# Graph attention layers, batch-normalised MLP, graph convolutions and windowed LSTMs

A Trainium2 kernel in Tile, and a series of changes to it. Each change is traced through the code, then its result is given.

The kernel works through 8192 node rows in sixteen blocks; for each block `layer0` applies dense attention, `layer1_scores` and `layer1_values` apply edge attention, and the result is stored to `x2_dram` and propagated into `A`. A second phase passes `A` through two linear layers with batch statistics kept per block. The last phase takes eight groups: `gcn` fills `H`, `lstm` rewrites `H` in place for window lengths 1 to 4, and `final` transposes, normalises and stores it. TensorE forms products and transposes in PSUM, ScalarE and VectorE evacuate them, and GpSimd scales the layer norms. Tiles come from pools with a fixed number of slots per tag, and Tile derives the waits for their data from the order in which the code accesses the tiles.

## The inputs

The reference program's inputs, by name, type and shape:

~~~text
x: float32 [128, 64, 256]
adj: float32 [64, 64]
L0_gnn_W: float32 [256, 256]
L0_gnn_a: float32 [512, 1]
L1_gnn_W_lin: float32 [256, 256]
L1_gnn_W_val: float32 [256, 256]
L1_gnn_a: float32 [4, 64]
L1_gnn_W_out: float32 [256, 256]
L1_gnn_src: int32 [512]
L1_gnn_dst: int32 [512]
L2_gnn_W1: float32 [512, 256]
L2_gnn_b1: float32 [512]
L2_gnn_g1: float32 [512]
L2_gnn_be1: float32 [512]
L2_gnn_W2: float32 [256, 512]
L2_gnn_b2: float32 [256]
L2_gnn_g2: float32 [256]
L2_gnn_be2: float32 [256]
L3_gnn_Wg0: float32 [256, 256]
L3_gnn_bg0: float32 [256]
L3_gnn_Wg1: float32 [256, 256]
L3_gnn_bg1: float32 [256]
L3_gnn_Wih: float32 [4, 1024, 256]
L3_gnn_Whh: float32 [4, 1024, 256]
L3_gnn_bih: float32 [4, 1024]
L3_gnn_bhh: float32 [4, 1024]
~~~

## The kernel

This version passes the check below.

~~~python
from contextlib import ExitStack
import concourse.bass as bass
import concourse.tile as tile
from concourse import mybir
from concourse.masks import make_identity
from concourse._compat import with_exitstack
F32 = mybir.dt.float32
I32 = mybir.dt.int32
AF = mybir.ActivationFunctionType
OP = mybir.AluOpType
AX = mybir.AxisListType
PSUM = bass.MemoryType.PSUM
DRAM = bass.MemoryType.DRAM
P = 128
NB = 128
N = 64
D = 256
KD = D // P
HEADS = 4
E = 512
EC = E // P
DH = 512
NQ = 16
PQ = 4
QT = 512
BH = 8 * HEADS
SKIP = 4
NEG = -1.0e30
LN_EPS = 1e-5
SLOPE = 0.2
@with_exitstack
def kernel_body(ctx: ExitStack, tc: tile.TileContext, i, out):
    nc = tc.nc
    const = ctx.enter_context(tc.tile_pool(name="const", bufs=1))
    small = ctx.enter_context(tc.tile_pool(name="small", bufs=4))
    main = ctx.enter_context(tc.tile_pool(name="main", bufs=1))
    dram = ctx.enter_context(tc.tile_pool(name="dram", bufs=1, space=DRAM))
    A = main.tile([P, NQ, 2 * QT], F32, name="A")
    x2_dram = [dram.tile([P, PQ * D], F32, name=f"x2_dram{q}") for q in range(NQ)]
    ident = const.tile([P, P], F32, name="ident")
    make_identity(nc, ident)
    mhalf = const.tile([P, 8], F32, name="mhalf")
    nc.vector.memset(mhalf, -0.5)
    def vec(name, src, n):
        t = const.tile([P, n], F32, name=name)
        nc.sync.dma_start(t, src.rearrange("(c p) -> p c", p=P))
        return t
    def bcast(pool, name, src):
        t = pool.tile([P, src.shape[0]], F32, name=name)
        nc.sync.dma_start(t, src.partition_broadcast(P))
        return t
    def weights(pool, name, src, engine=None, cols=None):
        src = src.rearrange("(k p) c -> p k c", p=P)
        t = pool.tile([P, src.shape[1], src.shape[2]], F32, name=name)
        (engine or nc.sync).dma_start(t, src)
        return t
    def rsqrt(dst, var, n):
        nc.vector.tensor_scalar_add(dst, var, LN_EPS)
        nc.gpsimd.tensor_tensor(dst, dst, mhalf[:, :n], OP.pow)
    def layernorm(dst, src, n, engine):
        st = small.tile([P, n, 6], F32, name=f"ln_st{n}")
        mv = small.tile([P, n, 2], F32, name=f"ln_mv{n}")
        rs = small.tile([P, n], F32, name=f"ln_rs{n}")
        for r in range(n):
            nc.vector.bn_stats(st[:, r, :], src[:, r, :])
            nc.vector.bn_aggr(mv[:, r, :], st[:, r, :])
        rsqrt(rs, mv[:, :, 1], n)
        for r in range(n):
            engine.tensor_scalar(dst[:, r, :], src[:, r, :], mv[:, r, 0:1], rs[:, r:r + 1],
                                 op0=OP.subtract, op1=OP.mult)
    bd = const.tile([P, P], F32, name="bd")
    nc.vector.memset(bd, 0.0)
    for s in range(2):
        nc.sync.dma_start(bd[s * N:(s + 1) * N, s * N:(s + 1) * N], i["adj"])
    bdT = const.tile([P, P], F32, name="bdT")
    x_view = i["x"].rearrange("(q c p) d -> q p c d", c=PQ, p=P)
    with ExitStack() as ph:
        wa = ph.enter_context(tc.tile_pool(name="wa", bufs=1))
        xp = ph.enter_context(tc.tile_pool(name="xp", bufs=2))
        xin = {}
        def load_x(q):
            xin[q] = xp.tile([P, PQ, D], F32, name="xin")
            nc.sync.dma_start(xin[q], x_view[q])
        load_x(0)
        w0 = weights(wa, "w0", i["L0_gnn_W"])
        load_x(1)
        wqv = wa.tile([P, KD, 2 * D], F32, name="wqv")
        nc.scalar.dma_start(wqv[:, :, :D], i["W_linT"].rearrange("(k p) c -> p k c", p=P))
        nc.scalar.dma_start(wqv[:, :, D:], i["W_valT"].rearrange("(k p) c -> p k c", p=P))
        wout = weights(wa, "wout", i["W_outT"], nc.scalar)
        wa1 = wa.tile([P, KD, P], F32, name="wa1")
        wa2 = wa.tile([P, KD, P], F32, name="wa2")
        wa4 = wa.tile([P, KD, HEADS], F32, name="wa4")
        mask = wa.tile([P, P], F32, name="mask")
        aht = wa.tile([P, P], F32, name="aht")
        apad = wa.tile([P, KD, 2 * BH - HEADS], F32, name="apad")
        gath = wa.tile([P, E], F32, name="gath")
        s_src = wa.tile([P, EC, N], F32, name="s_src")
        s_dst = wa.tile([P, EC, N], F32, name="s_dst")
        same = wa.tile([P, EC, E], F32, name="same")
        lb = wa.tile([P, E], F32, name="lb")
        seg = wa.tile([P, E + 1], F32, name="seg")
        with tc.tile_pool(name="setup", bufs=1) as su, tc.tile_pool(
            name="setup_ps", bufs=1, space=PSUM
        ) as sp:
            aL0 = bcast(su, "aL0", i["L0_gnn_a"])
            tmp = su.tile([P, KD, D], F32, name="tmp")
            col = su.tile([P, KD], F32, name="col")
            for n, dst in enumerate((wa1, wa2)):
                nc.vector.tensor_mul(tmp, w0, aL0[:, None, n * D:(n + 1) * D].to_broadcast([P, KD, D]))
                nc.vector.reduce_sum(col, tmp, axis=AX.X)
                nc.vector.tensor_copy(dst, col[:, :, None].to_broadcast([P, KD, P]))
            nc.vector.tensor_scalar(mask, bd, 0.0, NEG, op0=OP.is_equal, op1=OP.mult)
            aL1 = bcast(su, "aL1", i["L1_gnn_a"].rearrange("h d -> (h d)"))
            tmp2 = su.tile([P, KD, D], F32, name="tmp2")
            nc.vector.tensor_mul(tmp2, wqv[:, :, :D], aL1[:, None, :].to_broadcast([P, KD, D]))
            for k in range(KD):
                nc.vector.reduce_sum(wa4[:, k, :], tmp2[:, k, :].rearrange("p (h d) -> p h d", h=HEADS),
                                     axis=AX.X)
            nc.vector.memset(apad, 0.0)
            for h in range(HEADS):
                r0, c0 = (h % 2) * 64, BH - HEADS + h
                nc.sync.dma_start(apad[r0:r0 + 64, h // 2, c0:c0 + 1], i["L1_gnn_a"][h][:, None])
            nc.vector.tensor_scalar_mul(apad, apad, 1.0 - SLOPE)
            row_i = su.tile([P, 2, E], I32, name="row_i")
            col_i = su.tile([P, EC, 2], I32, name="col_i")
            for n, e in enumerate(("L1_gnn_src", "L1_gnn_dst")):
                nc.sync.dma_start(row_i[:, n, :], i[e].partition_broadcast(P))
                nc.sync.dma_start(col_i[:, :, n], i[e].rearrange("(c p) -> p c", p=P))
            col_f = su.tile([P, EC, 2], F32, name="col_f")
            nc.vector.tensor_copy(col_f, col_i)
            iota_e = su.tile([P, E], F32, name="iota_e")
            nc.gpsimd.iota(iota_e, pattern=[[1, E]], base=0, channel_multiplier=0,
                           allow_small_or_imprecise_dtypes=True)
            iota_c = su.tile([P, EC], F32, name="iota_c")
            nc.gpsimd.iota(iota_c, pattern=[[P, EC]], base=0, channel_multiplier=1,
                           allow_small_or_imprecise_dtypes=True)
            node = su.tile([P, 1], F32, name="node")
            for s in range(2):
                nc.gpsimd.iota(node[s * N:(s + 1) * N, :], pattern=[[0, 1]], base=0, channel_multiplier=1,
                               allow_small_or_imprecise_dtypes=True)
            key_r = su.tile([P, E], F32, name="key_r")
            key_c = su.tile([P, EC], F32, name="key_c")
            nc.vector.tensor_copy(key_r, row_i[:, 0, :])
            nc.vector.scalar_tensor_tensor(key_r, key_r, float(E), iota_e, op0=OP.mult, op1=OP.add)
            nc.vector.scalar_tensor_tensor(key_c, col_f[:, :, 0], float(E), iota_c, op0=OP.mult, op1=OP.add)
            rank = su.tile([P, EC], F32, name="rank")
            less = su.tile([P, E], F32, name="less")
            perm = su.tile([P, EC, E], F32, name="perm")
            for c in range(EC):
                nc.vector.tensor_scalar(less, key_r, key_c[:, c:c + 1], 0.0, op0=OP.is_lt, op1=OP.add,
                                        accum_out=rank[:, c:c + 1])
                nc.vector.tensor_scalar(perm[:, c, :], iota_e, rank[:, c:c + 1], None, op0=OP.is_equal)
            wide = su.tile([P, EC, 2, P], F32, name="wide")
            nc.vector.tensor_copy(wide, col_f[:, :, :, None].to_broadcast([P, EC, 2, P]))
            ends = su.tile([P, 2, E], F32, name="ends")
            for n in range(2):
                pe = sp.tile([P, E], F32, name="pe", bufs=2)
                for c in range(EC):
                    nc.tensor.matmul(pe, wide[:, c, n, :], perm[:, c, :], start=c == 0, stop=c == EC - 1)
                nc.vector.tensor_copy(ends[:, n, :], pe)
            pcol = sp.tile([P, EC, 2], F32, name="pcol")
            for r in range(EC):
                for c in range(EC):
                    nc.tensor.matmul(pcol[:, r, :], perm[:, c, r * P:(r + 1) * P], col_f[:, c, :],
                                     start=c == 0, stop=c == EC - 1)
            cols = su.tile([P, EC, 2], F32, name="cols")
            nc.vector.tensor_copy(cols, pcol)
            ohT = su.tile([P, 2, E], F32, name="ohT")
            nc.vector.tensor_scalar(ohT, ends, node, None, op0=OP.is_equal)
            nc.vector.tensor_add(gath, ohT[:, 0, :], ohT[:, 1, :])
            for c in range(EC):
                for n, dst in enumerate((s_src, s_dst)):
                    nc.vector.tensor_scalar(dst[:, c, :], iota_e[:, :N], cols[:, c, n:n + 1], None,
                                            op0=OP.is_equal)
                nc.vector.tensor_scalar(same[:, c, :], ends[:, 0, :], cols[:, c, 0:1], None, op0=OP.is_equal)
            nc.vector.memset(seg, 0.0)
            nc.vector.tensor_tensor(seg[:, 1:E], ends[:, 0, 1:], ends[:, 0, :E - 1], OP.not_equal)
            nc.vector.tensor_scalar_mul(seg[:, 1:E], seg[:, 1:E], NEG)
            ones = su.tile([P, P], F32, name="ones")
            nc.vector.memset(ones, 1.0)
            eps8 = su.tile([P, 1], F32, name="eps8")
            nc.vector.memset(eps8, 1e-8)
            pa = sp.tile([P, E], F32, name="pe", bufs=2)
            nc.tensor.matmul(pa[:N, :], bd[:N, :N], ohT[:N, 0, :], start=True, stop=True)
            sel = su.tile([N, E], F32, name="sel")
            nc.vector.tensor_mul(sel, pa[:N, :], ohT[:N, 1, :])
            pl = sp.tile([P, E], F32, name="pe", bufs=2)
            nc.tensor.matmul(pl, ones[:N, :], sel, start=True, stop=True)
            nc.scalar.activation(lb, pl, AF.Ln, bias=eps8)
            an = su.tile([P, P], F32, name="an")
            nc.vector.tensor_add(an, bd, ident)
            deg = su.tile([P, 4], F32, name="deg")
            nc.vector.reduce_sum(deg[:, 0:1], an, axis=AX.X)
            dg = su.tile([P, P], F32, name="dg")
            nc.vector.tensor_mul(dg, an, ident)
            nc.vector.reduce_sum(deg[:, 1:2], dg, axis=AX.X)
            pd = sp.tile([P, P], F32, name="pd", bufs=2)
            nc.tensor.matmul(pd[:, 0:1], an, ones[:, 0:1], start=True, stop=True)
            nc.vector.tensor_add(deg[:, 2:3], deg[:, 0:1], pd[:, 0:1])
            nc.vector.tensor_sub(deg[:, 2:3], deg[:, 2:3], deg[:, 1:2])
            nc.gpsimd.tensor_tensor(deg[:, 3:4], deg[:, 2:3], mhalf[:, 0:1], OP.pow)
            dd = su.tile([P, P], F32, name="dd")
            nc.vector.tensor_scalar_mul(dd, ident, deg[:, 3:4])
            ph_ = sp.tile([P, P], F32, name="pd", bufs=2)
            nc.tensor.matmul(ph_, an, dd, start=True, stop=True)
            nc.vector.tensor_scalar_mul(aht, ph_, deg[:, 3:4])
            pt = sp.tile([P, P], F32, name="pd", bufs=2)
            nc.tensor.transpose(pt, bd, ident)
            nc.vector.tensor_copy(bdT, pt)
        work = ph.enter_context(tc.tile_pool(name="work", bufs=2))
        ps = ph.enter_context(tc.tile_pool(name="ps", bufs=1, space=PSUM))
        def bank(shape, name="m", bufs=4):
            return ps.tile([P] + shape, F32, name=name, bufs=bufs)
        def transposed(src):
            t = work.tile([P, KD, QT], F32, name="tT")
            for k in range(KD):
                p_ = bank([PQ, P])
                for c in range(PQ):
                    nc.tensor.transpose(p_[:, c, :], src[:, c, k * P:(k + 1) * P], ident)
                nc.scalar.activation(t[:, k, :], p_.rearrange("p c t -> p (c t)"), AF.Copy)
            return t
        x1s, vs, ats = {}, {}, {}
        def layer0(q):
            x = xin.pop(q)
            xT = transposed(x)
            wh = work.tile([P, PQ, D], F32, name="wh", bufs=1)
            for c2 in range(2):
                p_ = bank([2, D])
                for c in range(2):
                    t0 = (2 * c2 + c) * P
                    for k in range(KD):
                        nc.tensor.matmul(p_[:, c, :], xT[:, k, t0:t0 + P], w0[:, k, :],
                                         start=k == 0, stop=k == KD - 1)
                nc.scalar.activation(wh[:, 2 * c2:2 * c2 + 2, :], p_, AF.Copy)
            sc = bank([PQ, P])
            for k in range(KD):
                nc.tensor.matmul(sc.rearrange("p c t -> p (c t)"), wa2[:, k, :], xT[:, k, :],
                                 start=k == 0, stop=False)
            for c in range(PQ):
                for k in range(KD):
                    nc.tensor.matmul(sc[:, c, :], xT[:, k, c * P:(c + 1) * P], wa1[:, k, :], start=False,
                                     stop=c == PQ - 1 and k == KD - 1)
            lr = work.tile([P, PQ, P], F32, name="lr", bufs=1)
            nc.scalar.activation(lr, sc, AF.Copy, scale=SLOPE)
            e = work.tile([P, PQ, P], F32, name="e0")
            nc.vector.tensor_max(e, sc, lr)
            nc.vector.tensor_add(e, e, mask[:, None, :].to_broadcast([P, PQ, P]))
            mx = small.tile([P, PQ], F32, name="mx")
            nc.vector.tensor_reduce(mx, e, AX.X, OP.max, negate=True)
            sm = small.tile([P, PQ], F32, name="sm")
            for c in range(PQ):
                nc.scalar.activation(e[:, c, :], e[:, c, :], AF.Exp, bias=mx[:, c:c + 1],
                                     accum_out=sm[:, c:c + 1])
            ri = small.tile([P, PQ], F32, name="ri")
            nc.vector.reciprocal(ri, sm)
            p_ = bank([PQ, P])
            for c in range(PQ):
                nc.tensor.transpose(p_[:, c, :], e[:, c, :], ident)
            eT = work.tile([P, PQ, P], F32, name="eT")
            nc.scalar.activation(eT, p_, AF.Copy)
            for c2 in range(2):
                p_ = bank([2, D])
                for c in range(2):
                    g = 2 * c2 + c
                    nc.tensor.matmul(p_[:, c, :], eT[:, g, :], wh[:, g, :], start=True, stop=True)
                for c in range(2):
                    g = 2 * c2 + c
                    nc.vector.scalar_tensor_tensor(x[:, g, :], p_[:, c, :], ri[:, g:g + 1], x[:, g, :],
                                                   op0=OP.mult, op1=OP.add)
            x1 = work.tile([P, PQ, D], F32, name="x1", bufs=3)
            layernorm(x1, x, PQ, nc.gpsimd)
            x1s[q] = x1
            if q + 2 < NQ:
                load_x(q + 2)
        def layer1_scores(q):
            x1T = transposed(x1s[q])
            qs = work.tile([P, PQ, D], F32, name="qs")
            v = work.tile([P, PQ, D], F32, name="v", bufs=3)
            vs[q] = v
            pS = bank([PQ, HEADS])
            for c in range(PQ):
                p_ = bank([2 * D])
                for k in range(KD):
                    nc.tensor.matmul(p_, x1T[:, k, c * P:(c + 1) * P], wqv[:, k, :],
                                     start=k == 0, stop=k == KD - 1)
                nc.scalar.activation(qs[:, c, :], p_[:, :D], AF.Copy)
                nc.vector.tensor_copy(v[:, c, :], p_[:, D:])
                for k in range(KD):
                    nc.tensor.matmul(pS[:, c, :], x1T[:, k, c * P:(c + 1) * P], wa4[:, k, :],
                                     start=k == 0, stop=k == KD - 1)
            spad = work.tile([P, PQ, 2, HEADS], F32, name="spad")
            nc.gpsimd.memset(spad, 0.0)
            for s in range(2):
                r = slice(s * N, (s + 1) * N)
                nc.scalar.activation(spad[r, :, s, :], pS[r], AF.Copy, scale=SLOPE)
            pe = bank([E], name="e", bufs=1)
            pend = []
            def reduce_heads(b, rl):
                for k in range(KD):
                    c0 = BH - HEADS - HEADS * b
                    nc.tensor.matmul(pe[:BH, :], apad[:, k, c0:c0 + BH], rl[k], start=b == 0 and k == 0,
                                     stop=False)
            for b in range(8):
                c, s = divmod(b, 2)
                r = slice(s * N, (s + 1) * N)
                rl = []
                for k in range(KD):
                    z = bank([E], name="z", bufs=2)
                    nc.tensor.matmul(z, qs[r, c, k * P:(k + 1) * P], gath[r, :], start=True, stop=True)
                    t = work.tile([P, E], F32, name="rl", bufs=4)
                    if k == 0:
                        nc.scalar.activation(t, z, AF.Relu)
                    else:
                        nc.vector.tensor_scalar_max(t, z, 0.0)
                    rl.append(t)
                pend.append((b, rl))
                if len(pend) > 1:
                    reduce_heads(*pend.pop(0))
            reduce_heads(*pend.pop(0))
            nc.tensor.matmul(pe[:BH, :], spad.rearrange("p c s h -> p (c s h)"), gath, start=False, stop=True)
            e = work.tile([BH, E], F32, name="e1", bufs=1)
            nc.vector.tensor_add(e, pe[:BH, :], lb[:BH, :])
            up = work.tile([BH, E], F32, name="up", bufs=1)
            dn = work.tile([BH, E], F32, name="dn", bufs=1)
            nc.vector.tensor_tensor_scan(up, seg[:BH, :E], e, NEG, OP.add, OP.max)
            nc.vector.tensor_tensor_scan(dn[:, ::-1], seg[:BH, 1:][:, ::-1], e[:, ::-1], NEG, OP.add, OP.max)
            nc.vector.tensor_max(up, up, dn)
            nc.vector.tensor_sub(e, e, up)
            nc.scalar.activation(e, e, AF.Exp)
            p_ = bank([EC, BH])
            for c in range(EC):
                nc.tensor.transpose(p_[:, c, :], e[:, c * P:(c + 1) * P], ident[:BH, :BH])
            at = work.tile([P, EC, BH], F32, name="at")
            nc.scalar.activation(at, p_, AF.Copy)
            p_ = bank([EC, BH])
            for c in range(EC):
                for cc in range(EC):
                    nc.tensor.matmul(p_[:, c, :], same[:, cc, c * P:(c + 1) * P], at[:, cc, :],
                                     start=cc == 0, stop=cc == EC - 1)
            rd = work.tile([P, EC, BH], F32, name="rd")
            nc.vector.reciprocal(rd, p_)
            nc.vector.tensor_mul(at, at, rd)
            ats[q] = at
        def layer1_values(q):
            x1, v, at = x1s.pop(q), vs.pop(q), ats.pop(q)
            pY = [bank([KD, PQ, N]) for _ in range(2)]
            for half in range(2):
                pA = bank([2, HEADS * N], name="pA", bufs=1)
                for c in range(EC):
                    pr = work.tile([P, 2, 2, HEADS * N], F32, name="pr", bufs=3)
                    eng = nc.gpsimd if c == EC - 1 else nc.vector
                    eng.tensor_tensor(
                        pr.rearrange("p c s (h n) -> p (c s h) n", h=HEADS),
                        s_src[:, c, None, :].to_broadcast([P, 16, N]),
                        at[:, c, half * 16:half * 16 + 16, None].to_broadcast([P, 16, N]),
                        OP.mult)
                    for s in range(2):
                        nc.tensor.matmul(pA[s * N:(s + 1) * N, :, :], s_dst[:, c, :], pr[:, :, s, :],
                                         start=c == 0, stop=c == EC - 1)
                am = work.tile([P, 2, HEADS * N], F32, name="am")
                nc.scalar.activation(am, pA, AF.Copy)
                for c in range(2):
                    g = 2 * half + c
                    for h in range(HEADS):
                        for s in range(2):
                            r = slice(s * N, (s + 1) * N)
                            r0 = (h % 2) * 64
                            nc.tensor.matmul(pY[s][r0:r0 + 64, h // 2, g, :], v[r, g, h * 64:(h + 1) * 64],
                                             am[r, c, h * N:(h + 1) * N], start=True, stop=True)
            yT = work.tile([P, KD, PQ, 2, N], F32, name="yT", bufs=1)
            for s in range(2):
                nc.scalar.activation(yT[:, :, :, s, :], pY[s], AF.Copy)
            for c2 in range(2):
                p_ = bank([2, D])
                for c in range(2):
                    for k in range(KD):
                        nc.tensor.matmul(p_[:, c, :], yT[:, k, 2 * c2 + c].rearrange("p s n -> p (s n)"),
                                         wout[:, k, :], start=k == 0, stop=k == KD - 1)
                xs = x1[:, 2 * c2:2 * c2 + 2, :]
                nc.vector.tensor_add(xs, p_, xs)
            x2 = work.tile([P, PQ, D], F32, name="x2")
            layernorm(x2, x1, PQ, nc.gpsimd)
            nc.sync.dma_start(x2_dram[q], x2.rearrange("p c d -> p (c d)"))
            for k in range(KD):
                p_ = bank([PQ, P])
                for c in range(PQ):
                    nc.tensor.matmul(p_[:, c, :], x2[:, c, k * P:(k + 1) * P], aht, start=True, stop=True)
                nc.scalar.activation(A[:, q, k * QT:(k + 1) * QT], p_.rearrange("p c t -> p (c t)"), AF.Copy)
        layer0(0)
        layer1_scores(0)
        for q in range(NQ):
            if q + 1 < NQ:
                layer0(q + 1)
                layer1_scores(q + 1)
            layer1_values(q)
    wd = ctx.enter_context(tc.tile_pool(name="wd", bufs=1))
    g4 = 4 * D
    wg = [weights(wd, f"wg{n}", i[f"L3_gnn_Wg{n}"]) for n in range(2)]
    bg = [bcast(wd, f"bg{n}", i[f"L3_gnn_bg{n}"]) for n in range(2)]
    wih, whh = {}, {}
    wih[1] = wd.tile([P, KD, 3 * D], F32, name="wih1")
    v1 = i["WihT"][0].rearrange("(k p) c -> p k c", p=P)
    bias = wd.tile([P, SKIP, 8], F32, name="bias")
    bias2 = wd.tile([P, SKIP, 8], F32, name="bias2")
    with ExitStack() as ph:
        wb = ph.enter_context(tc.tile_pool(name="wb", bufs=1))
        work = ph.enter_context(tc.tile_pool(name="work2", bufs=2))
        ps = ph.enter_context(tc.tile_pool(name="ps2", bufs=4, space=PSUM))
        w1 = weights(wb, "w1", i["W1T"])
        w2 = weights(wb, "w2", i["W2T"])
        nc.scalar.dma_start(wih[1][:, :, :D], v1[:, :, :D])
        nc.scalar.dma_start(wih[1][:, :, D:], v1[:, :, 2 * D:])
        wih[2] = weights(wd, "wih2", i["WihT"][1], nc.scalar)
        whh[2] = weights(wd, "whh2", i["WhhT"][1], nc.scalar)
        nc.sync.dma_start(bias, i["L3_gnn_bih"].rearrange("s (m p) -> p s m", p=P))
        nc.sync.dma_start(bias2, i["L3_gnn_bhh"].rearrange("s (m p) -> p s m", p=P))
        nc.vector.tensor_add(bias, bias, bias2)
        M1, M2 = DH // P, D // P
        b1, g1, be1 = (vec(n, i[f"L2_gnn_{n}"], M1) for n in ("b1", "g1", "be1"))
        b2, g2, be2 = (vec(n, i[f"L2_gnn_{n}"], M2) for n in ("b2", "g2", "be2"))
        Z = wb.tile([P, NQ, 2 * QT], F32, name="Z")
        st1 = wb.tile([P, M1, NQ, 6], F32, name="st1")
        st2 = wb.tile([P, M2, NQ, 6], F32, name="st2")
        sc1, sh1 = (wb.tile([P, M1], F32, name=n) for n in ("sc1", "sh1"))
        sc2, sh2 = (const.tile([P, M2], F32, name=n) for n in ("sc2", "sh2"))
        def batchnorm(scale, shift, st, gamma, beta, m):
            mv = wb.tile([P, m, 2], F32, name=f"bn_mv{m}")
            for r in range(m):
                nc.vector.bn_aggr(mv[:, r, :], st[:, r, :, :].rearrange("p q s -> p (q s)"))
            rsqrt(scale, mv[:, :, 1], m)
            nc.vector.tensor_mul(scale, scale, gamma)
            nc.vector.tensor_mul(shift, mv[:, :, 0], scale)
            nc.vector.tensor_sub(shift, beta, shift)
        def hidden(q, m):
            t = A if m < 2 else Z
            return t[:, q, (m % 2) * QT:(m % 2 + 1) * QT]
        for q in range(NQ):
            pz = []
            for m in range(M1):
                p_ = ps.tile([P, QT], F32, name="pz", bufs=8)
                for k in range(KD):
                    nc.tensor.matmul(p_, w1[:, k, m * P:(m + 1) * P], A[:, q, k * QT:(k + 1) * QT],
                                     start=k == 0, stop=k == KD - 1)
                pz.append(p_)
            for m in range(M1):
                nc.scalar.activation(hidden(q, m), pz[m], AF.Identity, bias=b1[:, m:m + 1])
                nc.vector.bn_stats(st1[:, m, q, :], hidden(q, m))
        batchnorm(sc1, sh1, st1, g1, be1, M1)
        for q in range(NQ):
            h = work.tile([P, M1, QT], F32, name="h")
            for m in range(M1):
                nc.scalar.activation(h[:, m, :], hidden(q, m), AF.Relu, bias=sh1[:, m:m + 1],
                                     scale=sc1[:, m:m + 1])
            for m in range(M2):
                p_ = ps.tile([P, QT], F32, name="pz", bufs=8)
                for k in range(M1):
                    nc.tensor.matmul(p_, w2[:, k, m * P:(m + 1) * P], h[:, k, :], start=k == 0,
                                     stop=k == M1 - 1)
                dst = A[:, q, :].rearrange("p (a m t) -> p a m t", a=2, m=M2)[:, :, m, :]
                nc.vector.tensor_scalar_add(dst, p_.rearrange("p (a t) -> p a t", a=2), b2[:, m:m + 1])
                nc.vector.bn_stats(st2[:, m, q, :], dst)
        batchnorm(sc2, sh2, st2, g2, be2, M2)
    we = ctx.enter_context(tc.tile_pool(name="we", bufs=1))
    work = ctx.enter_context(tc.tile_pool(name="work3", bufs=2))
    ps = ctx.enter_context(tc.tile_pool(name="ps3", bufs=1, space=PSUM))
    for p in (3, 4):
        wih[p] = weights(we, f"wih{p}", i["WihT"][p - 1], nc.scalar)
        whh[p] = weights(we, f"whh{p}", i["WhhT"][p - 1], nc.scalar)
    out_view = out.rearrange("(q a c p) d -> q a p c d", a=2, c=2, p=P)
    HT = QT // 2
    GB = 16
    NG = NB // GB
    halves = GB * N // HT
    def gbank(shape):
        return ps.tile([P] + shape, F32, name="g", bufs=3)
    Hs = {}
    def gcn(g):
        H = work.tile([P, KD, GB * N], F32, name="H")
        Hs[g] = H
        for a in range(halves):
            q, hf = divmod(g * halves + a, 2)
            x = work.tile([P, 2, D], F32, name="x2r", bufs=3)
            nc.sync.dma_start(x.rearrange("p c d -> p (c d)"), x2_dram[q][:, hf * 2 * D:(hf + 1) * 2 * D])
            blk = A[:, q, hf * QT:(hf + 1) * QT]
            z = work.tile([P, KD, HT], F32, name="st", bufs=5)
            for m in range(KD):
                nc.scalar.activation(z[:, m, :], blk[:, m * HT:(m + 1) * HT], AF.Identity,
                                     bias=sh2[:, m:m + 1], scale=sc2[:, m:m + 1])
            p_ = gbank([2, D])
            for c in range(2):
                for m in range(KD):
                    nc.tensor.transpose(p_[:, c, m * P:(m + 1) * P], z[:, m, c * P:(c + 1) * P], ident)
            nc.vector.tensor_add(x, p_, x)
            x3 = blk.rearrange("p (c d) -> p c d", c=2)
            layernorm(x3, x, 2, nc.gpsimd)
            p_ = gbank([KD, 2, P])
            for k in range(KD):
                for c in range(2):
                    nc.tensor.transpose(p_[:, k, c, :], x3[:, c, k * P:(k + 1) * P], ident)
            hT = work.tile([P, KD, HT], F32, name="hT")
            nc.vector.tensor_copy(hT, p_.rearrange("p k c t -> p k (c t)"))
            for n in range(2):
                p_ = gbank([2, D])
                for c in range(2):
                    for k in range(KD):
                        nc.tensor.matmul(p_[:, c, :], hT[:, k, c * P:(c + 1) * P], wg[n][:, k, :],
                                         start=k == 0, stop=k == KD - 1)
                y = work.tile([P, 2, D], F32, name="st", bufs=5)
                nc.vector.tensor_add(y, p_, bg[n][:, None, :].to_broadcast([P, 2, D]))
                p_ = gbank([KD, 2, P])
                for k in range(KD):
                    for c in range(2):
                        nc.tensor.matmul(p_[:, k, c, :], y[:, c, k * P:(k + 1) * P], bdT, start=True,
                                         stop=True)
                if n == 0:
                    hT = work.tile([P, KD, HT], F32, name="hT")
                    dst = hT
                else:
                    dst = H[:, :, a * HT:(a + 1) * HT]
                nc.vector.tensor_scalar_max(dst, p_.rearrange("p k c t -> p k (c t)"), 0.0)
    def lstm(g):
        H = Hs[g]
        for p in range(1, SKIP + 1):
            nw = N // p
            nb = min(GB, QT // nw)
            for b0 in range(0, GB, nb):
                Hw = H.rearrange("p k (b t) -> p k b t", b=GB)[:, :, b0:b0 + nb, :nw * p]
                Hw = Hw.rearrange("p k b (w s) -> p k b w s", s=p)
                win = nb * nw
                cell = work.tile([P, KD, nb, nw], F32, name="cell", bufs=1)
                hid = None
                for s in range(p):
                    last = s == p - 1
                    new = None if last else work.tile([P, KD, nb, nw], F32, name="hid")
                    ends = []
                    for j in range(KD):
                        gates = {}
                        names = ("i", "f", "g", "o") if s else ("i", "g", "o")
                        for n in names:
                            gates[n] = ps.tile([P, nb, nw], F32, name="l", bufs=5)
                        for n in names:
                            m = 2 * "ifgo".index(n) + j
                            mw = m - 2 if p == 1 and m > 1 else m
                            for k in range(KD):
                                nc.tensor.matmul(gates[n], wih[p][:, k, mw * P:(mw + 1) * P], Hw[:, k, :, :, s],
                                                 start=k == 0, stop=not s and k == KD - 1)
                        if s:
                            for n in names:
                                m = 2 * "ifgo".index(n) + j
                                for k in range(KD):
                                    nc.tensor.matmul(gates[n], whh[p][:, k, m * P:(m + 1) * P], hid[:, k],
                                                     start=False, stop=k == KD - 1)
                        act = {}
                        for n in names:
                            m = 2 * "ifgo".index(n) + j
                            act[n] = work.tile([P, nb, nw], F32, name=f"gate_{n}")
                            nc.scalar.activation(act[n], gates[n], AF.Tanh if n == "g" else AF.Sigmoid,
                                                 bias=bias[:, p - 1, m:m + 1])
                        if s:
                            nc.vector.tensor_mul(act["i"], act["i"], act["g"])
                            nc.gpsimd.tensor_tensor(cell[:, j], act["f"], cell[:, j], OP.mult)
                            nc.vector.tensor_add(cell[:, j], cell[:, j], act["i"])
                        else:
                            nc.vector.tensor_mul(cell[:, j], act["i"], act["g"])
                        nc.scalar.activation(act["g"], cell[:, j], AF.Tanh)
                        ends.append((j, act["o"], act["g"]))
                    for j, o, t in ends:
                        nc.vector.tensor_mul(Hw[:, j, :, :, s] if last else new[:, j], o, t)
                    hid = new
    def final(g):
        H = Hs.pop(g)
        for a in range(halves):
            q, hf = divmod(g * halves + a, 2)
            p_ = gbank([2, D])
            for c in range(2):
                t0 = a * HT + c * P
                for k in range(KD):
                    nc.tensor.transpose(p_[:, c, k * P:(k + 1) * P], H[:, k, t0:t0 + P], ident)
            y = work.tile([P, 2, D], F32, name="st", bufs=5)
            nc.vector.tensor_add(y, p_, A[:, q, hf * QT:(hf + 1) * QT].rearrange("p (c d) -> p c d", c=2))
            o = work.tile([P, 2, D], F32, name="st", bufs=5)
            layernorm(o, y, 2, nc.gpsimd)
            nc.sync.dma_start(out_view[q, hf], o)
    gcn(0)
    for g in range(NG):
        lstm(g)
        if g + 1 < NG:
            gcn(g + 1)
        final(g)
_AS_IS = ["adj", "L0_gnn_W", "L1_gnn_a", "L1_gnn_src", "L1_gnn_dst", "L2_gnn_b1", "L2_gnn_g1", "L2_gnn_be1",
          "L2_gnn_b2", "L2_gnn_g2", "L2_gnn_be2", "L3_gnn_Wg0", "L3_gnn_bg0", "L3_gnn_Wg1", "L3_gnn_bg1",
          "L3_gnn_bih", "L3_gnn_bhh"]
def _laid_out(inputs):
    import numpy as np
    a = {n: np.asarray(inputs[n]) for n in inputs}
    o = {n: a[n] for n in _AS_IS}
    o["x"] = a["x"].reshape(NB * N, D)
    o["L0_gnn_a"] = a["L0_gnn_a"].reshape(-1)
    o["W_linT"] = a["L1_gnn_W_lin"].T
    o["W_valT"] = a["L1_gnn_W_val"].T
    o["W_outT"] = a["L1_gnn_W_out"].T
    o["W1T"] = a["L2_gnn_W1"].T
    o["W2T"] = a["L2_gnn_W2"].T
    o["WihT"] = a["L3_gnn_Wih"].transpose(0, 2, 1)
    o["WhhT"] = a["L3_gnn_Whh"].transpose(0, 2, 1)
    return {n: np.ascontiguousarray(v) for n, v in o.items()}
def kernel(**inputs):
    import numpy as _np
    import concourse.bacc as _bacc
    from concourse.bass_utils import run_bass_kernel_spmd as _run
    nc = _bacc.Bacc("TRN2", target_bir_lowering=False, num_devices=1)
    arrays, aps = {}, {}
    for name, a in _laid_out(inputs).items():
        arrays[f"in_{name}"] = a
        aps[name] = nc.dram_tensor(f"in_{name}", a.shape, mybir.dt.from_np(a.dtype), kind="ExternalInput").ap()
    out = nc.dram_tensor("out_0", (NB * N, D), F32, kind="ExternalOutput").ap()
    with tile.TileContext(nc) as tc:
        kernel_body(tc, aps, out)
    r = _run(nc, [arrays], core_ids=[0])
    return _np.asarray(r.results[0]["out_0"]).reshape(NB, N, D)
~~~

## The check

Each version is built for the chip and then run in the instruction-level simulator with its race detector on. The run must end, and the outputs must be finite and agree with the reference within bounds. A version can fail by a data race (a PSUM bank conflict among them), a semaphore race, a deadlock, NaN or inf, wrong values, a read of memory that it has not written, or a refusal by the build. The simulator fills memory that was never written with NaN and refuses most reads of bytes that still belong to an earlier tile. Tile gives a tile its slot at its first write; tiles of one tag take their slots in the order in which the code first writes them, while other ready work may be reordered; a deadlock over slots is found when the kernel is built.

## Change 1, to the kernel above

~~~diff
--- before.py
+++ after.py
@@ -76,10 +76,10 @@
     x_view = i["x"].rearrange("(q c p) d -> q p c d", c=PQ, p=P)
     with ExitStack() as ph:
         wa = ph.enter_context(tc.tile_pool(name="wa", bufs=1))
-        xp = ph.enter_context(tc.tile_pool(name="xp", bufs=2))
+        work = ph.enter_context(tc.tile_pool(name="work", bufs=2))
         xin = {}
         def load_x(q):
-            xin[q] = xp.tile([P, PQ, D], F32, name="xin")
+            xin[q] = work.tile([P, PQ, D], F32, name="xin")
             nc.sync.dma_start(xin[q], x_view[q])
         load_x(0)
         w0 = weights(wa, "w0", i["L0_gnn_W"])
@@ -528,12 +528,11 @@
                 Hw = H.rearrange("p k (b t) -> p k b t", b=GB)[:, :, b0:b0 + nb, :nw * p]
                 Hw = Hw.rearrange("p k b (w s) -> p k b w s", s=p)
                 win = nb * nw
-                cell = work.tile([P, KD, nb, nw], F32, name="cell", bufs=1)
+                cell = work.tile([P, KD, nb, nw], F32, name="cell", bufs=1, padded_shape=None)
                 hid = None
                 for s in range(p):
                     last = s == p - 1
                     new = None if last else work.tile([P, KD, nb, nw], F32, name="hid")
-                    ends = []
                     for j in range(KD):
                         gates = {}
                         names = ("i", "f", "g", "o") if s else ("i", "g", "o")
@@ -564,9 +563,8 @@
                         else:
                             nc.vector.tensor_mul(cell[:, j], act["i"], act["g"])
                         nc.scalar.activation(act["g"], cell[:, j], AF.Tanh)
-                        ends.append((j, act["o"], act["g"]))
-                    for j, o, t in ends:
-                        nc.vector.tensor_mul(Hw[:, j, :, :, s] if last else new[:, j], o, t)
+                        dst = Hw[:, j, :, :, s] if last else new[:, j]
+                        nc.vector.tensor_mul(dst, act["o"], act["g"])
                     hid = new
     def final(g):
         H = Hs.pop(g)
~~~

The change opens `work` early in place of `xp` and takes `xin` from it, keeps the later `work` pool, passes `padded_shape=None` for `cell`, and multiplies into `Hw` or `new` inside the `j` loop. Two things are to be checked: whether the `j = 1` gate matmuls read `Hw[:, 0, :, :, s]` as `gcn` left it, and whether both `work` pools fit in SBUF together.

`Hw` is a view of `H`. When `last` holds, `nc.vector.tensor_mul(dst, act["o"], act["g"])` for `j = 0` writes `Hw[:, 0, :, :, s]`. The `j = 1` gate matmuls come later in the code and read `Hw[:, k, :, :, s]` for `k` 0 and 1, so they take the new hidden state where the input belongs. That is a fault of values, met only by a kernel that runs.

`load_x` looks up `work` at each call. `load_x(0)` and `load_x(1)` find the early pool, giving it an `xin` tag of 2 × 4,096 = 8,192 bytes per partition. Calls from `layer0` find the later pool, which gains the same 8,192 beside its other tags' 100,608: 108,800 in all.

The Trainium skill's page "SBUF — State Buffer" leaves 208 KiB, 212,992 bytes. `A` takes 65,536, `const` and `small` at least 3,360, `wa` 28,192 and the early pool 8,192, so at most 107,712 remain. The later `work` is at least 1,088 bytes too large, and the build stops before any value is computed.

Verdict: the build refuses it.

Result: the version was refused by the build.

~~~text
ValueError: Not enough space for pool "work" with 106.25 kb per partition, max_allocated=0 in MemoryType.SB. There was 105.03125 kb per partition left
  Pool allocated at kernel.py:211
  line 617, in kernel: kernel_body(tc, aps, out)
~~~

## Change 2, to the kernel above

~~~diff
--- before.py
+++ after.py
@@ -76,10 +76,10 @@
     x_view = i["x"].rearrange("(q c p) d -> q p c d", c=PQ, p=P)
     with ExitStack() as ph:
         wa = ph.enter_context(tc.tile_pool(name="wa", bufs=1))
-        xp = ph.enter_context(tc.tile_pool(name="xp", bufs=2))
+        work = ph.enter_context(tc.tile_pool(name="work", bufs=2))
         xin = {}
         def load_x(q):
-            xin[q] = xp.tile([P, PQ, D], F32, name="xin")
+            xin[q] = work.tile([P, PQ, D], F32, name="xin")
             nc.sync.dma_start(xin[q], x_view[q])
         load_x(0)
         w0 = weights(wa, "w0", i["L0_gnn_W"])
~~~

The change replaces the `xp` pool with an early pool named `work`, from which `load_x` takes `xin`, and leaves the later assignment of `work` in place. Two things are to be checked: whether SBUF holds both `work` pools beside `A` and `wa`, and whether each `xin` tile keeps its bytes until `layer0` last reads it, whichever pool `work` names when `load_x` runs.

`load_x` reads the variable `work` when it is called. `load_x(0)` and `load_x(1)` run before the second assignment, so the early pool holds two `xin` slots of 4,096 bytes per partition, 8,192. `load_x(q + 2)` inside `layer0` runs after it, so the later pool gets an `xin` tag of 8,192 as well. Its other tags sum to 100,608: `x1`, `v`, `pr` 12,288 each; `tT`, `qs`, `rl`, `x2` 8,192 each; `wh`, `e0`, `eT`, `am`, `yT` 4,096 each; the rest 10,496. The pool needs 108,800.

Of about 208 KiB of usable bytes, `A` takes 65,536, `const` and `small` at least 3,360, `wa` 28,192 and the early pool 8,192. All stay open, and at most about 107,700 bytes remain, at least about 1,100 too few for the later pool.

Blocks 0 and 1 keep the early slots to themselves. From block 2 on, `xin[q + 2]` reuses the slot of `xin[q]` after `layernorm(x1, x, PQ, nc.gpsimd)`, so the bytes of `xin` are safe. The space is not there, and the build refuses.

Verdict: the build refuses it.

Result: the version was refused by the build.

~~~text
ValueError: Not enough space for pool "work" with 106.25 kb per partition, max_allocated=0 in MemoryType.SB. There was 105.03125 kb per partition left
  Pool allocated at kernel.py:211
  line 619, in kernel: kernel_body(tc, aps, out)
~~~

## Change 3, to the kernel above

~~~diff
--- before.py
+++ after.py
@@ -76,10 +76,10 @@
     x_view = i["x"].rearrange("(q c p) d -> q p c d", c=PQ, p=P)
     with ExitStack() as ph:
         wa = ph.enter_context(tc.tile_pool(name="wa", bufs=1))
-        xp = ph.enter_context(tc.tile_pool(name="xp", bufs=2))
+        work = ph.enter_context(tc.tile_pool(name="work", bufs=2))
         xin = {}
         def load_x(q):
-            xin[q] = xp.tile([P, PQ, D], F32, name="xin")
+            xin[q] = work.tile([P, PQ, D], F32, name="xin")
             nc.sync.dma_start(xin[q], x_view[q])
         load_x(0)
         w0 = weights(wa, "w0", i["L0_gnn_W"])
@@ -208,7 +208,6 @@
             pt = sp.tile([P, P], F32, name="pd", bufs=2)
             nc.tensor.transpose(pt, bd, ident)
             nc.vector.tensor_copy(bdT, pt)
-        work = ph.enter_context(tc.tile_pool(name="work", bufs=2))
         ps = ph.enter_context(tc.tile_pool(name="ps", bufs=1, space=PSUM))
         def bank(shape, name="m", bufs=4):
             return ps.tile([P] + shape, F32, name=name, bufs=bufs)
@@ -533,7 +532,6 @@
                 for s in range(p):
                     last = s == p - 1
                     new = None if last else work.tile([P, KD, nb, nw], F32, name="hid")
-                    ends = []
                     for j in range(KD):
                         gates = {}
                         names = ("i", "f", "g", "o") if s else ("i", "g", "o")
@@ -564,9 +562,8 @@
                         else:
                             nc.vector.tensor_mul(cell[:, j], act["i"], act["g"])
                         nc.scalar.activation(act["g"], cell[:, j], AF.Tanh)
-                        ends.append((j, act["o"], act["g"]))
-                    for j, o, t in ends:
-                        nc.vector.tensor_mul(Hw[:, j, :, :, s] if last else new[:, j], o, t)
+                        dst = Hw[:, j, :, :, s] if last else new[:, j]
+                        nc.vector.tensor_mul(dst, act["o"], act["g"])
                     hid = new
     def final(g):
         H = Hs.pop(g)
~~~

The change opens `work` before the setup block in place of `xp`, drops the later `work` pool, and multiplies into `Hw` or `new` inside the `j` loop instead of after it. Two things are to be checked: whether `work` fits in SBUF alongside the `setup` pool, and whether the `j = 1` gate matmuls read `Hw[:, 0, :, :, s]` as `gcn` left it.

The one `work` pool now opens before `setup` and stays open until `ph` closes, so it spans all its tags while `setup` is open. `xin` takes 8,192 bytes per partition and the other tags 100,608, together 108,800. The Trainium skill's page "SBUF — State Buffer" gives 208 KiB usable, 212,992 bytes. `A` holds 65,536, `const` and `small` at least 3,360, `wa` 28,192. After `work`, at most 7,104 bytes remain.

`setup` has one slot per tag. `perm` is `[P, EC, E]` in F32, 8,192 bytes, already more than what is left. With `row_i`, `wide`, `ends` and `ohT` at 4,096 each and the rest, the pool needs 42,304. It cannot be placed.

In `lstm`, the `j = 0` multiply into `Hw[:, 0, :, :, s]` now precedes the `j = 1` matmuls, which read `Hw[:, k, :, :, s]` for both `k`. They would read hidden state instead of the step's input. That second fault shows only in values, and the build ends at the `setup` pool first.

Verdict: the build refuses it.

Result: the version was refused by the build.

~~~text
ValueError: Not enough space for pool "setup" with 41.3125 kb per partition, max_allocated=0 in MemoryType.SB. There was 6.78125 kb per partition left
  Pool allocated at kernel.py:103
  line 616, in kernel: kernel_body(tc, aps, out)
~~~

## Change 4, to the kernel above

~~~diff
--- before.py
+++ after.py
@@ -389,13 +389,14 @@
                 nc.scalar.activation(A[:, q, k * QT:(k + 1) * QT], p_.rearrange("p c t -> p (c t)"), AF.Copy)
         layer0(0)
         layer1_scores(0)
+        layer0(1)
         for q in range(NQ):
             if q + 1 < NQ:
-                layer0(q + 1)
                 layer1_scores(q + 1)
+            if q + 2 < NQ:
+                layer0(q + 2)
             layer1_values(q)
     wd = ctx.enter_context(tc.tile_pool(name="wd", bufs=1))
-    g4 = 4 * D
     wg = [weights(wd, f"wg{n}", i[f"L3_gnn_Wg{n}"]) for n in range(2)]
     bg = [bcast(wd, f"bg{n}", i[f"L3_gnn_bg{n}"]) for n in range(2)]
     wih, whh = {}, {}
~~~

The change issues `layer0` one block further ahead, placing `layer0(q + 2)` between `layer1_scores(q + 1)` and `layer1_values(q)`, and removes the unused `g4`. Two things are to be checked: whether the three slots of `x1` cover every block still awaiting `layer1_values`, and whether the two slots of `xin` let each `load_x` write only after `layer0` has finished with the slot's earlier tile.

`x1` tiles are made by `layer0` and dropped by `layer1_values`. In trip `q`, `layer0(q + 2)` makes the tile of block `q + 2` while blocks `q` and `q + 1` still await `layer1_values`: three tiles, three slots. The new tile takes the slot of block `q - 1`, whose last accesses, the `tensor_add` into `xs` and `layernorm(x2, x1, PQ, nc.gpsimd)`, stand in the trip before. Its slot wait therefore points only at earlier code.

`xin` has two slots. `load_x(q + 2)` is the last act of `layer0(q)`, after the transposes, the `scalar_tensor_tensor` into `x` and `layernorm(x1, x, PQ, nc.gpsimd)`. It reuses the slot of `xin[q]`, and Tile makes the DMA wait for those accesses. `layer0(q + 2)` pops the tile two `layer0` calls later.

`layer0(0)`, `layer0(1)` and the trips 0 to 13 cover all 16 blocks once, each before its `layer1_scores`. `v` and `at` hold blocks `q` and `q + 1` in three and two slots. `g4` had no reader.

Verdict: it passes the check.

Result: the version passed the check.

## Change 5, on top of change 4

~~~diff
--- before.py
+++ after.py
@@ -49,7 +49,7 @@
         t = pool.tile([P, src.shape[0]], F32, name=name)
         nc.sync.dma_start(t, src.partition_broadcast(P))
         return t
-    def weights(pool, name, src, engine=None, cols=None):
+    def weights(pool, name, src, engine=None):
         src = src.rearrange("(k p) c -> p k c", p=P)
         t = pool.tile([P, src.shape[1], src.shape[2]], F32, name=name)
         (engine or nc.sync).dma_start(t, src)
@@ -268,7 +268,7 @@
                     g = 2 * c2 + c
                     nc.vector.scalar_tensor_tensor(x[:, g, :], p_[:, c, :], ri[:, g:g + 1], x[:, g, :],
                                                    op0=OP.mult, op1=OP.add)
-            x1 = work.tile([P, PQ, D], F32, name="x1", bufs=3)
+            x1 = work.tile([P, PQ, D], F32, name="x1", bufs=4)
             layernorm(x1, x, PQ, nc.gpsimd)
             x1s[q] = x1
             if q + 2 < NQ:
@@ -473,13 +473,15 @@
     GB = 16
     NG = NB // GB
     halves = GB * N // HT
+    assert halves == SKIP
     def gbank(shape):
         return ps.tile([P] + shape, F32, name="g", bufs=3)
     Hs = {}
-    def gcn(g):
-        H = work.tile([P, KD, GB * N], F32, name="H")
-        Hs[g] = H
-        for a in range(halves):
+    def gcn(g, parts):
+        if g not in Hs:
+            Hs[g] = work.tile([P, KD, GB * N], F32, name="H")
+        H = Hs[g]
+        for a in parts:
             q, hf = divmod(g * halves + a, 2)
             x = work.tile([P, 2, D], F32, name="x2r", bufs=3)
             nc.sync.dma_start(x.rearrange("p c d -> p (c d)"), x2_dram[q][:, hf * 2 * D:(hf + 1) * 2 * D])
@@ -520,15 +522,14 @@
                 else:
                     dst = H[:, :, a * HT:(a + 1) * HT]
                 nc.vector.tensor_scalar_max(dst, p_.rearrange("p k c t -> p k (c t)"), 0.0)
-    def lstm(g):
+    def lstm(g, steps):
         H = Hs[g]
-        for p in range(1, SKIP + 1):
+        for p in steps:
             nw = N // p
             nb = min(GB, QT // nw)
             for b0 in range(0, GB, nb):
                 Hw = H.rearrange("p k (b t) -> p k b t", b=GB)[:, :, b0:b0 + nb, :nw * p]
                 Hw = Hw.rearrange("p k b (w s) -> p k b w s", s=p)
-                win = nb * nw
                 cell = work.tile([P, KD, nb, nw], F32, name="cell", bufs=1)
                 hid = None
                 for s in range(p):
@@ -583,11 +584,12 @@
             o = work.tile([P, 2, D], F32, name="st", bufs=5)
             layernorm(o, y, 2, nc.gpsimd)
             nc.sync.dma_start(out_view[q, hf], o)
-    gcn(0)
+    gcn(0, range(halves))
     for g in range(NG):
-        lstm(g)
-        if g + 1 < NG:
-            gcn(g + 1)
+        for p in range(1, SKIP + 1):
+            lstm(g, [p])
+            if g + 1 < NG:
+                gcn(g + 1, [p - 1])
         final(g)
 _AS_IS = ["adj", "L0_gnn_W", "L1_gnn_a", "L1_gnn_src", "L1_gnn_dst", "L2_gnn_b1", "L2_gnn_g1", "L2_gnn_be1",
           "L2_gnn_b2", "L2_gnn_g2", "L2_gnn_be2", "L3_gnn_Wg0", "L3_gnn_bg0", "L3_gnn_Wg1", "L3_gnn_bg1",
~~~

The change gives `x1` a fourth slot, splits `gcn` and `lstm` into parts, interleaves the parts of `gcn(g + 1)` with the steps of `lstm(g)`, and removes unused names. Two things are to be checked: whether the first phase's pools fit in SBUF with four `x1` slots, and whether the two slots of `H` hold group `g` until `final(g)` while group `g + 1` is written.

An `x1` slot is `[P, PQ, D]` in F32, 4,096 bytes per partition. `work` grows from 100,608 to 104,704 bytes, beside 8,192 for `xp`, 28,192 for `wa`, 65,536 for `A` and 3,360 for `const` and `small`. The sum is 209,984, under the 212,992 usable bytes (208 KiB) of the Trainium skill's page "SBUF — State Buffer". `setup` has closed before `work` opens, so the first phase fits.

`Hs[g + 1]` is made by `gcn(g + 1, [0])`, after `lstm(g, [1])`. Its first write, the `tensor_scalar_max` into `dst`, needs a slot of tag `H`. One holds group `g`; the other held group `g - 1`, whose last readers are the transposes of `final(g - 1)` in the trip before. Group `g + 2` is first written after `final(g)`.

`halves` is 16 × 64 // 256 = 4, equal to `SKIP`, so parts 0 to 3 fill all 1,024 columns of `H` before `lstm(g + 1, [1])`. Group `g` touches blocks `2g` and `2g + 1` of `A`, disjoint from those of `g + 1`. The removed names had no reader.

Verdict: it passes the check.

Result: the version passed the check.

## Change 6, to the kernel above

~~~diff
--- before.py
+++ after.py
@@ -76,10 +76,10 @@
     x_view = i["x"].rearrange("(q c p) d -> q p c d", c=PQ, p=P)
     with ExitStack() as ph:
         wa = ph.enter_context(tc.tile_pool(name="wa", bufs=1))
-        xp = ph.enter_context(tc.tile_pool(name="xp", bufs=2))
+        work = ph.enter_context(tc.tile_pool(name="work", bufs=2))
         xin = {}
         def load_x(q):
-            xin[q] = xp.tile([P, PQ, D], F32, name="xin")
+            xin[q] = work.tile([P, PQ, D], F32, name="xin")
             nc.sync.dma_start(xin[q], x_view[q])
         load_x(0)
         w0 = weights(wa, "w0", i["L0_gnn_W"])
@@ -208,7 +208,6 @@
             pt = sp.tile([P, P], F32, name="pd", bufs=2)
             nc.tensor.transpose(pt, bd, ident)
             nc.vector.tensor_copy(bdT, pt)
-        work = ph.enter_context(tc.tile_pool(name="work", bufs=2))
         ps = ph.enter_context(tc.tile_pool(name="ps", bufs=1, space=PSUM))
         def bank(shape, name="m", bufs=4):
             return ps.tile([P] + shape, F32, name=name, bufs=bufs)
@@ -528,7 +527,7 @@
                 Hw = H.rearrange("p k (b t) -> p k b t", b=GB)[:, :, b0:b0 + nb, :nw * p]
                 Hw = Hw.rearrange("p k b (w s) -> p k b w s", s=p)
                 win = nb * nw
-                cell = work.tile([P, KD, nb, nw], F32, name="cell", bufs=1)
+                cell = work.tile([P, KD, nb, nw], F32, name="cell", bufs=1, padded_shape=None)
                 hid = None
                 for s in range(p):
                     last = s == p - 1
@@ -564,9 +563,8 @@
                         else:
                             nc.vector.tensor_mul(cell[:, j], act["i"], act["g"])
                         nc.scalar.activation(act["g"], cell[:, j], AF.Tanh)
-                        ends.append((j, act["o"], act["g"]))
-                    for j, o, t in ends:
-                        nc.vector.tensor_mul(Hw[:, j, :, :, s] if last else new[:, j], o, t)
+                        dst = Hw[:, j, :, :, s] if last else new[:, j]
+                        nc.vector.tensor_mul(dst, act["o"], act["g"])
                     hid = new
     def final(g):
         H = Hs.pop(g)
~~~

The change opens one `work` pool before the setup block, replacing `xp` and the later `work`, passes `padded_shape=None` for `cell`, and multiplies into `Hw` or `new` inside the `j` loop. Two things are to be checked: whether the `j = 1` gate matmuls read `Hw[:, 0, :, :, s]` as `gcn` left it, and whether `work` fits in SBUF alongside `setup`.

In the last step of each window, `dst` is `Hw[:, j, :, :, s]`, a view of `H`. The multiply for `j = 0` now stands before the gate matmuls of `j = 1`, and these read `Hw[:, k, :, :, s]` for `k` 0 and 1. Tile keeps that order, so they would read `o * tanh(cell)` in half of their contraction, not the step's input. This damages values, which needs a kernel that has been built.

`work` is opened before `setup` and closes only with `ph`. It carries `xin`, 2 × 4,096 bytes per partition, and 100,608 bytes of other tags: 108,800. Of about 208 KiB of usable bytes, `A` takes 65,536, `const` and `small` at least 3,360 and `wa` 28,192, which leaves at most about 7,100 once `work` is placed.

`setup` holds `perm` at 8,192 bytes, `row_i`, `wide`, `ends` and `ohT` at 4,096 each, seven tiles of 2,048, and 3,392 in smaller ones: 42,304. `perm` alone is over the remainder, so the pool cannot be placed and the build stops there.

Verdict: the build refuses it.

Result: the version was refused by the build.

~~~text
ValueError: Not enough space for pool "setup" with 41.3125 kb per partition, max_allocated=0 in MemoryType.SB. There was 6.78125 kb per partition left
  Pool allocated at kernel.py:103
  line 617, in kernel: kernel_body(tc, aps, out)
~~~

## Change 7, to the kernel above

~~~diff
--- before.py
+++ after.py
@@ -564,9 +564,8 @@
                         else:
                             nc.vector.tensor_mul(cell[:, j], act["i"], act["g"])
                         nc.scalar.activation(act["g"], cell[:, j], AF.Tanh)
-                        ends.append((j, act["o"], act["g"]))
-                    for j, o, t in ends:
-                        nc.vector.tensor_mul(Hw[:, j, :, :, s] if last else new[:, j], o, t)
+                        dst = Hw[:, j, :, :, s] if last else new[:, j]
+                        nc.vector.tensor_mul(dst, act["o"], act["g"])
                     hid = new
     def final(g):
         H = Hs.pop(g)
~~~

The change moves the final multiply of each `lstm` step into the `j` loop, so that `Hw[:, j, :, :, s]` or `new[:, j]` is written as each `j` ends. Two things are to be checked: whether `new` and `hid` occupy different slots until the last `whh` matmul reads `hid`, and whether the `j = 1` gate matmuls read `Hw[:, 0, :, :, s]` as `gcn` left it.

`new` and `hid` are successive tiles of tag `hid`, which has two slots. At step `s`, `new` takes the slot of the tile before `hid`; that tile's last readers are the `whh` matmuls of an earlier step. The `j = 1` matmuls on `hid[:, k]` therefore read the other slot, and writing `new[:, 0]` early does not touch them. This place holds.

At the last step the target is `Hw[:, j, :, :, s]`, a view of `H`. For `j = 0`, the gate matmuls read `Hw[:, k, :, :, s]` for `k` 0 and 1, and then `nc.vector.tensor_mul(dst, act["o"], act["g"])` overwrites `Hw[:, 0, :, :, s]`. For `j = 1`, the matmuls with `wih[p]` read both `k` again. They follow that write in the code, so Tile makes them wait for it.

Their `k = 0` half is hidden state, not the input. With `p = 1`, `s = 0` is the last step, so this strikes all 64 tokens and features 128 to 255 of each. Later window lengths read that `H`, and the output is wrong.

Verdict: it gives wrong values.

Result: the version gave wrong values.

~~~text
output 0 (128, 64, 256): relative error 1.693e-01 (under 2e-2 is asked for); farthest at (65, 60, 232): -2.6393511295318604 for -1.085823655128479
~~~
